# A change to a kernel

A Trainium2 kernel in Tile for eight cores. Each change is traced through the code before it is run; then its result is given, and at the end why.

## The inputs

From the reference program:

~~~python
kernel_name = 'mk_seq_preln_d1_jaxref_r8_88239e'
~~~

The reference program's inputs, by name, type and shape, before any split over the cores:

~~~text
L0_attn_x: bfloat16 [4, 1024, 128]
L0_attn_Wq: bfloat16 [128, 128]
L0_attn_bq: bfloat16 [128]
L0_attn_Wk: bfloat16 [128, 128]
L0_attn_bk: bfloat16 [128]
L0_attn_Wv: bfloat16 [128, 128]
L0_attn_bv: bfloat16 [128]
L0_attn_Wo: bfloat16 [128, 128]
L0_attn_bo: bfloat16 [128]
L0_ffn_ew: bfloat16 [6, 3]
L0_ffn_act_w: bfloat16 [6]
L0_ffn_We: bfloat16 [20, 128, 128]
L0_ffn_be: bfloat16 [20, 128]
L0_ffn_Wq: bfloat16 [6, 128, 128]
L0_ffn_Wk: bfloat16 [6, 128, 128]
L0_ffn_Wv: bfloat16 [6, 128, 128]
L0_ffn_Wo: bfloat16 [6, 128, 128]
L0_ffn_ln_g: bfloat16 [128]
L0_ffn_ln_b: bfloat16 [128]
~~~

## The kernel

This version passes the check below. Parts that the changes do not touch are left out, as marked.

~~~python
from contextlib import ExitStack
import concourse.bass as bass
from concourse import mybir
from concourse.masks import make_identity
F32 = mybir.dt.float32
BF = mybir.dt.bfloat16
AF = mybir.ActivationFunctionType
ALU = mybir.AluOpType
AX = mybir.AxisListType
N_NODE = 6
EQ, EK, EV, IK, IV = [], [], [], [], []
_l = 0
for _c in range(N_NODE):
    _n = min(_c + 1, 5)
    EQ.append(_l + _n - 1)
    EK.append(_l)
    EV.append(_l + _n // 2)
    IK.append(_c - _n)
    IV.append(_c - _n + _n // 2)
    _l += _n
R_BQ, R_BV, R_BO, R_G, R_B = 20, 21, 22, 23, 24
NVEC = 25
N_PT = 6
SHIFT = 40.0 * 8 ** 0.5
BOUND2 = (100.0 ** 2 * 8) / 1.03
class Ring:
    def __init__(self, n):
        self.n, self.hist = n, []
class Slot:
    def __init__(self, ring):
        self.ring, self.freed = ring, None
class Op:
    __slots__ = ("t", "eng", "dur", "fn", "alloc", "free", "mode", "wait", "deps", "succ", "left", "ready", "i", "st", "lane", "alt")
SWITCH, ISSUE = 110, 60
TUNE = dict(E=7.4, EJ=1.1, PV=16.0, PJ=3.7, KV=9.0, VV=10.9, SL=150, MP=2, LP=0, ER=1, FM=3.3, QM=31.9, NO=-6.6, CT=9.4, Q=23.5, OUT=-11.7, SK=1, U=17.0, E0=11.0, EP=0.0, XV=2.3, XA=18.3)
LAT = {"P": 190, "A": 190, "V": 150, "G": 150}
SAME = {"P": 0, "A": 60, "V": 120, "G": 100}
class Plan:
    def __init__(self):
        self.ops, self.writer, self.readers = [], {}, {}
    def op(self, t, eng, dur, fn, r=(), w=(), alloc=(), free=(), mode=None, wait=0, lane=None):
        o = Op()
        o.lane = lane
        o.t, o.eng, o.dur, o.fn, o.alloc, o.free, o.mode, o.wait = t, eng, dur, fn, alloc, free, mode, wait
        o.alt = dict(zip("AV", dur)) if eng == "X" else None
        o.deps, o.succ, o.ready, o.i = set(), [], 0.0, len(self.ops)
        for k in r:
            if k in self.writer:
                o.deps.add(self.writer[k])
            self.readers.setdefault(k, []).append(o)
        for k in w:
            if k in self.writer:
                o.deps.add(self.writer[k])
            o.deps.update(self.readers.pop(k, ()))
            self.writer[k] = o
        o.deps.discard(o)
        self.ops.append(o)
        return o
    def order(self):
        free = {"P": 0.0, "A": 0.0, "V": 0.0, "G": 0.0}
        mode, lanes = None, [0.0, 0.0]
# ... lines 62 to 70 left out
        while len(out) < len(self.ops):
            best = None
            for e, cs in cand.items():
# ... lines 74 to 90 left out
                m = min(x[0] for x in lst)
                def key(x):
                    p = x[1]
                    t = p.t
                    if p.alt:
                        t += TUNE["XV"] if e == "V" else TUNE["XA"]
                    if e == "P":
                        if p.mode != mode:
                            t += TUNE["MP"]
                        elif p.lane is not None and lanes[p.lane] >= lanes[1 - p.lane]:
                            t += TUNE["LP"]
                    return (t, p.i)
# ... lines 103 to 131 left out
            for n in o.succ:
                n.left -= 1
                lat = SAME[o.eng] if n.eng == o.eng else LAT[o.eng]
                n.ready = max(n.ready, end + lat + n.wait)
                if not n.left:
                    for x in "AV" if n.alt else n.eng:
# ... lines 138 to 142 left out
def input_shard_spec():
    return {"L0_attn_x": (("core_a", "core_b"), None, None)}
def kernel(tc, ins, outs):
# ... lines 146 to 151 left out
    with ExitStack() as es:
        const = es.enter_context(tc.sbuf_pool(name="const", bufs=1))
        wk = es.enter_context(tc.sbuf_pool(name="wk", bufs=2))
        ptp = es.enter_context(tc.sbuf_pool(name="ptp", bufs=N_PT))
        psB = es.enter_context(tc.psum_pool(name="psB", bufs=3))
# ... lines 157 to 159 left out
        for key in ("x", 0, 1, 2, "f"):
            for h in range(2):
                rx[key, h] = const.tile([128, 8, 256], BF, name=f"rx{key}_{h}")
# ... lines 163 to 171 left out
        xo = const.tile([128, 4, 128], BF, name="xo")
        xt = const.tile([128, 4, 128], BF, name="xt")
# ... lines 174 to 177 left out
        w0 = const.tile([128, 4, 128], BF, name="w0")
        for i, n in enumerate(("Wq", "Wk", "Wv", "Wo")):
            (nc.scalar, nc.sync)[i % 2].dma_start(out=w0[:, i, :], in_=ins["L0_attn_" + n][:, :])
        vec = const.tile([NVEC, 128], BF, name="vec")
# ... lines 182 to 190 left out
        sc = const.tile([1, 24], BF, name="sc")
        nc.sync.dma_start(out=sc[:, 0:18], in_=ins["L0_ffn_ew"][:, :].flatten().unsqueeze(0))
        nc.sync.dma_start(out=sc[:, 18:24], in_=ins["L0_ffn_act_w"][:].unsqueeze(0))
        We = const.tile([128, 20, 128], BF, name="We")
        nc.sync.dma_start(out=We[:], in_=ins["L0_ffn_We"][:, :, :].rearrange("e i o -> i e o"))
        WF = {}
        for n in ("Wq", "Wk", "Wv", "Wo"):
            WF[n] = const.tile([128, 6, 128], BF, name="F" + n)
# ... lines 199 to 209 left out
        def evac(o, i, bias=None, eng="a"):
            if eng == "v":
                if bias is None:
                    nc.vector.tensor_copy(o, i)
                else:
                    nc.vector.tensor_scalar(o, i, bias, None, op0=ALU.add)
            elif bias is None:
                nc.scalar.activation(o, i, AF.Copy)
            else:
                nc.scalar.activation(o, i, AF.Identity, bias=bias)
        ident = const.tile([128, 128], BF, name="ident")
        make_identity(nc, ident[:])
        mhalf = const.tile([128, 8], F32, name="mhalf")
        nc.gpsimd.memset(mhalf[:], -0.5)
        ones = const.tile([1, 128], BF, name="ones")
# ... lines 225 to 227 left out
        WQ0 = const.tile([128, 16, 32], BF, name="WQ0")
        WK0 = const.tile([128, 16, 32], BF, name="WK0")
        IQ0 = const.tile([128, 16, 32], BF, name="IQ0")
        WVO0 = const.tile([128, 2, 128], BF, name="WVO0")
# ... lines 232 to 235 left out
        def norm_stats(src_list, eps, n):
            mv = wk.tile([128, n, 2], F32, name="mv", tag=f"mv{n}")
            for i, s in enumerate(src_list):
                st = wk.tile([128, 6], F32, name="st", tag="st", bufs=4)
                nc.vector.bn_stats(st[:], s)
                nc.vector.bn_aggr(mv[:, i, :], st[:])
            ve = wk.tile([128, n], F32, name="ve", tag=f"ve{n}")
            nc.gpsimd.tensor_scalar(ve[:], mv[:, :, 1], eps, None, op0=ALU.add)
            rs = wk.tile([128, n], F32, name="rs", tag=f"rs{n}")
            nc.gpsimd.tensor_tensor(rs[:], ve[:], mhalf[:, 0:n], op=ALU.pow)
            return mv, rs
        def pmt(shape, dt=F32):
            return psM.tile(shape, dt, name="pm")
# ... lines 249 to 257 left out
        hT = [const.tile([128, 512], BF, name=f"hT{s}") for s in range(2)]
        sts = [norm_stats([src[:, t, :] for t in range(4)], 1e-5, 4) for src in (xo, xt)]
        kone[8] = const.tile([128, 1], F32, name="kone8")
        nc.vector.tensor_reduce(out=kone[8][:], in_=idv[:, :, 8:9], axis=AX.XY, op=ALU.add)
        mean_w = const.tile([128, 1], BF, name="mean_w")
        nc.vector.memset(mean_w[:], -1.0 / 1024)
        nhm = const.tile([128, 1], F32, name="nhm")
        hTc = [const.tile([128, 512], BF, name=f"hTc{s}") for s in range(2)]
        pmean = psA.tile([128, 1], F32, name="acc")
        pts = []
        for s, src in ((0, xo), (1, xt)):
            mv, rs = sts[s]
            hb = wk.tile([128, 4, 128], BF, name="hb")
            pt = psB.tile([128, 512], BF, name="B")
            pts.append(pt)
            for t in range(4):
                nc.vector.tensor_scalar(
                    hb[:, t, :], src[:, t, :], mv[:, t, 0:1], rs[:, t : t + 1], op0=ALU.subtract, op1=ALU.mult
                )
                nc.tensor.transpose(pt[:, t * 128 : (t + 1) * 128], hb[:, t, :], ident[:])
                nc.tensor.matmul(pmean[:], hb[:, t, :], mean_w[:], start=(s + t == 0), stop=(s == 1 and t == 3))
            evac(hT[s][:], pt[:])
        evac(nhm[:], pmean[:], eng="v")
        for s in range(2):
            evac(hTc[s][:], pts[s][:], bias=nhm[:], eng="v")
        vT = const.tile([128, NVEC], BF, name="vT")
        bQ0 = const.tile([128, 4], F32, name="bQ0")
        bQB = const.tile([128, 4], F32, name="bQB")
        nkone = const.tile([128, 1], F32, name="nkone")
        scb = const.tile([128, 24], F32, name="scb")
        bcs = const.tile([128, 3, 128], F32, name="bcs")
        xb = const.tile([128, 4, 128], F32, name="xb")
        pv = psA.tile([128, NVEC + 1], BF, name="acc")
        nc.tensor.transpose(pv[:, 0:NVEC], vec[:], ident[0:NVEC, 0:NVEC])
        evac(vT[:], pv[:, 0:NVEC], eng="v")
        pb = psA.tile([128, 32], F32, name="acc")
# ... lines 294 to 303 left out
        def op(*a, **k):
            return plan.op(*a, **k)
        RB, RACC, RPM, RPT = Ring(3), Ring(2), Ring(1), Ring(N_PT)
        accb = psA.tile([128, 2, 256], F32, name="acc")
        n_acc = [0]
        def pm_op(t, pe_dur, build, r, w, evacs, ring=None):
            sl = Slot(ring or RPM)
            box = {}
            def pe():
                box["p"] = build()
            p = op(t, "P", pe_dur, pe, r=r, w=[sl], alloc=[sl], mode=128)
            es_ = []
            for i, (eng, dur, fn, r2, w2) in enumerate(evacs):
                e = op(
                    t,
                    eng,
                    dur,
                    (lambda e, fn=fn: fn(box["p"], e)) if eng == "X" else (lambda fn=fn: fn(box["p"])),
                    r=[sl] + list(r2),
                    w=w2,
                    free=[sl] if i == len(evacs) - 1 else [],
                )
                es_.append(e)
                p.deps |= e.deps
            p.deps -= set(es_)
            p.deps.discard(p)
            return box
        def xdur(n, bias):
            return (50 + 0.834 * n + (93 if bias else 0), 66 + 1.042 * n + (60 if bias else 0))
        def ev(n, o, bias, w, r=()):
            return ("X", xdur(n, bias), lambda p, e: evac(o(), p, bias=bias() if bias else None, eng=e), r, w)
        def make_k(t, KT, kn, g, s, WK, src, dk, r):
            def build():
                pk = pmt([128, 512])
                nc.tensor.matmul(pk[:], WK()[:, g * 128 : (g + 1) * 128], src(), start=True, stop=True)
                return pk[:]
# ... lines 340 to 347 left out
        def make_v(t, V, vn, s, H, dk, WV, src, r):
            def build():
                pk = pmt([128, 4, H, dk])
                for t in range(4):
                    nc.tensor.matmul(
                        pk[:, t, :, :].rearrange("p h d -> p (h d)"),
                        src()[:, t * 128 : (t + 1) * 128],
                        WV(),
                        start=True,
                        stop=True,
                    )
                return pk[:]
            pm_op(t, 430, build, r, [], [ev(512, lambda: V[:, 4 * s : 4 * s + 4, :, 0:dk], None, [("V", vn, s)])])
        class Unit:
            def __init__(self, name, dk, G, scale, WQ, bQ, src, KT, kn, V, vn):
                self.name, self.dk, self.G, self.scale = name, dk, G, scale
                self.WQ, self.bQ, self.src = WQ, bQ, src
                self.KT, self.kn, self.V, self.vn = KT, kn, V, vn
                self.QT, self.QM, self.m2 = {}, {}, {}
                self.PT, self.acc = {}, {}
                self.ctx = None
            def q(self, t, gs, r):
                def build():
                    pq = pmt([128, len(gs), 256])
                    for i, g in enumerate(gs):
                        nc.tensor.matmul(
                            pq[:, i, :], self.WQ()[:, g * 128 : (g + 1) * 128], self.src(), start=True, stop=True
                        )
                    return pq
                def out(p, i, g, eng):
                    self.QT[g] = wk.tile([128, 256], BF, name="QT", tag="QT", bufs=10)
                    evac(self.QT[g][:], p[:, i, :], bias=self.bQ()[:, g : g + 1], eng=eng)
                pm_op(
                    t,
                    215 * len(gs),
                    build,
                    r,
                    [],
                    [
                        ("X", xdur(256, 1), lambda p, e, i=i, g=g: out(p, i, g, e), (), [("QT", self.name, g)])
                        for i, g in enumerate(gs)
                    ],
                )
            def s_step(self, t, g, qt, pr, kh):
                dk, nm = self.dk, self.name
                sl = Slot(RB)
                box = {}
                def pe():
                    if g not in self.m2:
                        self.m2[g] = wk.tile([128, 2, 2, 2, 2], F32, name="m2", tag="m2", bufs=6)
                    S = box["S"] = psB.tile([128, 2, 512], F32, name="B")
                    for jj in range(2):
                        j = 2 * pr + jj
                        nc.tensor.matmul(
                            S[:, jj, :],
                            self.QT[g][32 * j : 32 * j + 32, qt * 128 : (qt + 1) * 128],
                            self.KT[32 * j : 32 * j + 32, g, kh * 512 : (kh + 1) * 512],
                            start=True,
                            stop=True,
                            tile_position=(32 * j, 0),
                        )
                op(t, "P", 430, pe, r=[("QT", nm, g), ("K", self.kn, g, kh)], w=[sl], alloc=[sl], mode=32, lane=pr)
                op(
                    t,
                    "V",
                    1131,
                    lambda: nc.vector.reduce_max(self.m2[g][:, kh, qt, pr, :], box["S"][:], axis=AX.X),
                    r=[sl],
                    w=[("m2", nm, g, qt, pr, kh)],
                    free=[sl],
                )
            def fin_max(self, t, g, qt):
                dk, nm = self.dk, self.name
                def f():
                    nc.vector.tensor_reduce(
                        out=mx[dk, g % 2][:, qt, :, dk],
                        in_=self.m2[g][:, :, qt, :, :].rearrange("p k a b -> p (a b) k"),
                        axis=AX.X,
                        op=ALU.max,
                        negate=True,
                    )
                op(
                    t,
                    "V",
                    80,
                    f,
                    r=[("m2", nm, g, qt, b, c) for b in range(2) for c in range(2)],
                    w=[("M", dk, g % 2, qt)],
                )
            def qm(self, t, g, qt, r):
                qs = slice(qt * 128, (qt + 1) * 128)
                def build():
                    M = mx[self.dk, g % 2]
                    pq = pmt([128, 128])
                    nc.tensor.matmul(
                        pq[:], self.WQ()[:, g * 128 : (g + 1) * 128], self.src()[:, qs], start=True, stop=False
                    )
                    nc.tensor.matmul(
                        pq[:], M[:, qt, :, :].rearrange("p j r -> p (j r)"), ident[:], start=False, stop=True
                    )
                    return pq
                def out(p, e):
                    if g not in self.QM:
                        self.QM[g] = wk.tile([128, 256], BF, name="QM", bufs=4)
                    evac(self.QM[g][:, qs], p[:], bias=self.bQ()[:, g : g + 1], eng=e)
# ... lines 453 to 460 left out
            def e_step(self, t, g, qt, pr, kq):
# ... lines 462 to 470 left out
                def pe():
                    if first:
                        self.PT[g, pr].tile = ptp.tile([128, 2, 8, 256], BF, name="PT")
                    ST = box["S"] = psB.tile([128, 2, 512], F32, name="B")
                    for kk in range(4):
                        for jj in range(2):
                            j = 2 * pr + jj
                            kt = 4 * kq + kk
                            nc.tensor.matmul(
                                ST[:, jj, kk * 128 : (kk + 1) * 128],
                                self.KT[32 * j : 32 * j + 32, g, kt * 128 : (kt + 1) * 128],
                                self.QM[g][32 * j : 32 * j + 32, qs],
                                start=True,
                                stop=True,
                                tile_position=(32 * j, 0),
                            )
                def act():
                    nc.scalar.activation(
                        self.PT[g, pr].tile[:, :, 4 * kq : 4 * kq + 4, qs],
                        box["S"][:].rearrange("p j (k q) -> p j k q", k=4),
                        AF.Exp,
                        scale=self.scale,
                    )
# ... lines 494 to 504 left out
                op(t, "A", 904, act, r=[sl], w=[("PT", nm, g, pr, qt, kq)], free=[sl])
            def pv(self, t, g, pr, qt, jj):
                nm = self.name
                first = (pr, qt, jj) == (TUNE["ER"], 0, 0)
                alloc = []
                if first:
                    self.acc[g] = Slot(RACC)
                    alloc = [self.acc[g]]
                def pe():
                    if first:
                        o = accb[:, n_acc[0] % 2, 0 : 8 * (self.dk + 1)]
                        n_acc[0] += 1
                        self.acc[g].tile = o.rearrange("p (a j d) -> p a j d", a=2, j=4)
                    j = 2 * pr + jj
                    for kt in range(8):
                        nc.tensor.matmul(
                            self.acc[g].tile[:, qt, j, :],
                            self.PT[g, pr].tile[:, jj, kt, qt * 128 : (qt + 1) * 128],
                            self.V[:, kt, 4 * g + j, :],
                            start=(kt == 0),
                            stop=(kt == 7),
                        )
# ... lines 527 to 540 left out
            def norm(self, t, g):
                dk, nm = self.dk, self.name
                box = {}
                def f1():
                    acc = self.acc[g].tile
                    rc = box["rc"] = wk.tile([128, 2, 4, 1], F32, name="rc", bufs=4)
                    nc.vector.reciprocal(rc[:], acc[:, :, :, dk : dk + 1])
                def f2():
                    acc = self.acc[g].tile
                    if self.ctx is None:
                        self.ctx = wk.tile([128, 2, 4 * self.G, dk], BF, name="ctx", tag="ctx", bufs=3)
                    nc.vector.tensor_tensor(
                        out=self.ctx[:, :, 4 * g : 4 * g + 4, :],
                        in0=acc[:, :, :, 0:dk],
                        in1=box["rc"][:].to_broadcast([128, 2, 4, dk]),
                        op=ALU.mult,
                    )
# ... lines 558 to 560 left out
            def make_cT(self, t):
                def build():
                    pc = pmt([128, 256], BF)
                    for qt in range(2):
                        nc.tensor.transpose(
                            pc[:, qt * 128 : (qt + 1) * 128],
                            self.ctx[:, qt, :, :].rearrange("p h d -> p (h d)"),
                            ident[:],
                        )
                    return pc
                def out(p, e):
                    self.cT = wk.tile([128, 256], BF, name="cT", bufs=4)
                    evac(self.cT[:], p[:], eng=e)
                pm_op(
                    t,
                    200,
                    build,
                    [("ctx", self.name, g) for g in range(self.G)],
                    [],
                    [("X", xdur(256, 0), out, (), [("cT", self.name)])],
                )
            def attention(self, T0, qr, bounded=False):
                T = TUNE
                for g in range(self.G):
                    t0 = T0 + 8 * g
                    for qt in range(2):
                        for i in range(4):
                            pr, kh = (i % 2, i // 2) if T["SK"] else divmod(i, 2)
                            if not bounded:
                                self.s_step(t0 + 4 * qt + i, g, qt, pr, kh)
                        if not bounded:
                            self.fin_max(t0 - T["FM"], g, qt)
                            self.qm(t0 - T["QM"], g, qt, qr)
                        for i in range(4):
                            pr, kq = divmod(i, 2)
                            if T["SK"]:
                                pr, kq = kq, pr
                            if T["ER"]:
                                pr = 1 - pr
                            e0 = T["E0"] if bounded else T["E"]
                            self.e_step(t0 + 4 * qt + e0 + T["EJ"] * i, g, qt, pr, kq)
                        for pr in (1, 0) if T["ER"] else (0, 1):
                            for jj in range(2):
                                self.pv(
                                    t0 + 4 * qt + T["PV"] + T["PJ"] * (1 - pr if T["ER"] else pr) + jj / 2, g, pr, qt, jj
                                )
                    self.norm(t0 - T["NO"], g)
                self.make_cT(T0 - T["CT"])
        KT0 = const.tile([128, 4, 1024], BF, name="KT0")
        V0 = const.tile([128, 8, 16, 9], BF, name="V0")
        x1 = const.tile([128, 4, 128], F32, name="x1")
        x1b = const.tile([128, 4, 128], F32, name="x1b")
        nT = {}
        for c in range(-1, 5):
            w = 2 if c <= 2 else 1
            nT[c] = [const.tile([128, w, 256], BF, name=f"n{c+1}_{h}") for h in range(2)]
        def nsrc(c, h):
            return nT[c][h][:].rearrange("p a q -> p (a q)")
        def send(t, key, h, src, r):
            op(
                t,
                "G",
                400,
                lambda: cc.remote_dma_broadcast_einops(
                    rx[key, h][:], src(), remote_sem=sem[key, h], repeat="R p f -> S p R f"
                ),
                r=r,
                w=[("sent", key, h)],
            )
        def receive(t, key, h, dst):
            def f():
                cc.wait_inc(sem[key, h], 16, acquire=[rx[key, h][:]])
                nc.gpsimd.tensor_copy(dst(), rx[key, h][:, bass.ds(partner, 1), :].rearrange("p r f -> p (r f)"))
            op(t, "G", 500, f, r=[("sent", key, h)], w=[("nT", key, h, 1)], wait=4500)
        def bias_rows_pe():
            pbo = pmt([128, 3, 128])
# ... lines 637 to 648 left out
        def xb_add():
            nc.gpsimd.tensor_tensor(xb[:], bcs[:, 0:1, :].to_broadcast([128, 4, 128]), xo[:], op=ALU.add)
        for i in range(2):
            mx[8, i] = const.tile([128, 2, 4, 32], BF, name=f"mx8_{i}")
            nc.gpsimd.memset(mx[8, i][:], 0.0)
        nc.gpsimd.memset(V0[:, :, :, 8:9], 1.0)
        for i in range(2):
            mx[16, i] = const.tile([128, 2, 4, 32], BF, name=f"mx16_{i}")
            nc.gpsimd.memset(mx[16, i][:], 0.0)
        kone[16] = const.tile([128, 1], F32, name="kone16")
# ... lines 659 to 675 left out
        for u in U0:
            for g in range(4):
                u.QM[g] = const.tile([128, 256], BF, name=f"Q0_{u.name[1]}_{g}")
        def q0(t, h):
            u = U0[h]
            def build():
                pq = psB.tile([128, 2, 512], F32, name="B")
                pq = pq[:].rearrange("p a (b q) -> p (a b) q", b=2)
                for g in range(4):
                    nc.tensor.matmul(
                        pq[:, g, :], WQ0f[:, g * 128 : (g + 1) * 128], u.src(), start=True, stop=True
                    )
                return pq
            def out(p, g, eng):
                evac(u.QM[g][:], p[:, g, :], bias=bQB[:, g : g + 1], eng=eng)
# ... lines 691 to 702 left out
        def k0(t, g):
            def build():
                pk = psB.tile([128, 2, 512], F32, name="B")
                for s in range(2):
                    nc.tensor.matmul(pk[:, s, :], WK0f[:, g * 128 : (g + 1) * 128], hTc[s][:], start=True, stop=True)
                return pk[:].rearrange("p s k -> p (s k)")
# ... lines 709 to 717 left out
        def v0(t):
            def build():
                pv = psB.tile([128, 2, 512], F32, name="B")
                pv = pv[:].rearrange("p s (t h d) -> p (s t) h d", t=4, d=8)
                for t in range(8):
                    nc.tensor.matmul(
                        pv[:, t, :, :].rearrange("p h d -> p (h d)"),
                        hT[t // 4][:, (t % 4) * 128 : (t % 4 + 1) * 128],
                        WVO0[:, 0, :],
                        start=True,
                        stop=True,
                    )
                return pv
            pm_op(t, 500, build, [], [], [ev(1024, lambda: V0[:, :, :, 0:8], None, [("V", "L0", 0), ("V", "L0", 1)])], ring=RB)
        sq = const.tile([128, 12, 128], F32, name="sq")
        nrm = const.tile([128, 12, 16], F32, name="nrm")
        mqk = const.tile([128, 2], BF, name="mqk")
        mx2 = const.tile([1, 2], F32, name="mx2")
        prod = const.tile([1, 1], F32, name="prod")
        flag = const.tile([1, 1], mybir.dt.int32, name="flag")
        WQc, WKc = WQ0[:, :, 0:8], WK0[:, :, 0:8]
        def bound(t):
            for b, (src, Wc) in enumerate(((0, WQc), (0, WKc), (1, WKc))):
                sl = Slot(RB)
                box = {}
                def pe(src=src, Wc=Wc, b=b, box=box):
                    S = box["S"] = psB.tile([128, 2, 512], F32, name="B")
                    for i in range(4):
                        o = S[:, 0, i * 128 : (i + 1) * 128]
                        h_ = (hTc if b else hT)[src]
                        nc.tensor.matmul(o, h_[:, i * 128 : (i + 1) * 128], Wc, start=True, stop=(b > 0))
                        if b == 0:
                            nc.tensor.matmul(
                                o,
                                ident[0:NVEC, R_BQ : R_BQ + 1].to_broadcast([NVEC, 128]),
                                vec[:],
                                start=False,
                                stop=True,
                            )
                def square(b=b, box=box):
                    nc.scalar.activation(
                        sq[:, 4 * b : 4 * b + 4, :], box["S"][:, 0, :].rearrange("p (a c) -> p a c", a=4), AF.Square
                    )
                op(t, "P", 500, pe, w=[sl], alloc=[sl], mode=128)
                op(t, "A", 478, square, r=[sl], w=[("sq", b)], free=[sl])
                op(
                    t,
                    "V",
                    600,
                    lambda b=b: nc.vector.tensor_reduce(
                        out=nrm[:, 4 * b : 4 * b + 4, :].rearrange("p a h -> p (a h)"),
                        in_=sq[:, 4 * b : 4 * b + 4, :].rearrange("p a (h d) -> p (a h) d", d=8),
                        axis=AX.X,
                        op=ALU.add,
                    ),
                    r=[("sq", b)],
                    w=[("nrm", b)],
                )
            def mxs():
                for i, (lo, hi) in enumerate(((0, 4), (4, 12))):
                    nc.vector.reduce_max(mqk[:, i : i + 1], nrm[:, lo:hi, :].rearrange("p a h -> p (a h)"), axis=AX.X)
            op(t, "V", 330, mxs, r=[("nrm", b) for b in range(3)], w=["mqk"])
            def tr():
                p = pmt([1, 2, 128], BF)
                for i in range(2):
                    nc.tensor.transpose(p[:, i, :], mqk[:, i : i + 1], ident[:])
                return p
            def fin_(p):
                nc.vector.reduce_max(mx2[:], p[:], axis=AX.X)
                nc.vector.tensor_tensor(out=prod[:], in0=mx2[:, 0:1], in1=mx2[:, 1:2], op=ALU.mult)
                nc.vector.tensor_scalar(flag[:], prod[:], BOUND2, None, op0=ALU.is_gt)
            pm_op(t, 100, tr, ["mqk"], [], [("V", 700, fin_, (), ["flag"])])
        def true_max():
            for h in range(2):
                for g in range(4):
                    u = U0[h]
                    m2 = wk.tile([128, 2, 2, 2, 2], F32, name="m2", tag="m2", bufs=6)
                    for qt in range(2):
                        for pr in range(2):
                            for kh in range(2):
                                S = psB.tile([128, 2, 512], F32, name="B")
# ... lines 799 to 809 left out
                    M = mx[8, g % 2]
# ... lines 811 to 827 left out
        def stats_ops(t, u, srcs, eps, r, w):
            def f1():
                u.mv = wk.tile([128, 2, 2], F32, name="mv", tag="mvu", bufs=3)
                u.bst = wk.tile([128, 2, 6], F32, name="bst", bufs=3)
                for i, s in enumerate(srcs()):
                    nc.vector.bn_stats(u.bst[:, i, :], s)
            def f2():
                for i in range(2):
                    nc.vector.bn_aggr(u.mv[:, i, :], u.bst[:, i, :])
            def f3():
                ve = wk.tile([128, 2], F32, name="ve", tag="veu", bufs=3)
                nc.gpsimd.tensor_scalar(ve[:], u.mv[:, :, 1], eps, None, op0=ALU.add)
                u.rs = wk.tile([128, 2], F32, name="rs", tag="rsu", bufs=3)
                nc.gpsimd.tensor_tensor(u.rs[:], ve[:], mhalf[:, 0:2], op=ALU.pow)
# ... lines 842 to 844 left out
        def l0_out(t, h):
            u = U0[h]
            def build():
                po = pmt([128, 2, 128])
                for qt in range(2):
                    nc.tensor.matmul(
                        po[:, qt, :], u.cT[:, qt * 128 : (qt + 1) * 128], WVO0[:, 1, :], start=True, stop=True
                    )
                return po
            def add(p):
                nc.vector.tensor_tensor(
                    out=x1[:, 2 * h : 2 * h + 2, :], in0=p[:], in1=xb[:, 2 * h : 2 * h + 2, :], op=ALU.add
                )
            pm_op(t, 250, build, [("cT", u.name)], [], [("V", 340, add, ["xb"], [("x1", h)])])
            stats_ops(t, u, lambda: [x1[:, 2 * h + i, :] for i in range(2)], 1e-5, [("x1", h)], f"l0{h}")
            def nb():
                u.nb = wk.tile([128, 2, 128], BF, name="nb")
                for i in range(2):
                    nc.vector.tensor_scalar(
                        u.nb[:, i, :],
                        x1[:, 2 * h + i, :],
                        u.mv[:, i, 0:1],
                        u.rs[:, i : i + 1],
                        op0=ALU.subtract,
                        op1=ALU.mult,
                    )
            op(t, "V", 350, nb, r=[f"l0{h}rs", f"l0{h}mv", ("x1", h)], w=[("nb", h)])
            def build2():
                pc = pmt([128, 256], BF)
                for i in range(2):
                    nc.tensor.transpose(pc[:, i * 128 : (i + 1) * 128], u.nb[:, i, :], ident[:])
                return pc[:]
# ... lines 877 to 894 left out
        W = [dict() for _ in range(N_NODE)]
        def prep(c, t, ring=None):
            w = W[c]
            pst = (lambda sh, dt=F32: psB.tile(sh, dt, name="B")) if ring else pmt
            def pool1():
                w["WeS"] = const.tile([128, 3, 128], BF, name=f"WeS{c}")
                for i, e in enumerate((EQ[c], EK[c], EV[c])):
                    nc.gpsimd.tensor_scalar(
                        w["WeS"][:, i, :], We[:, e, :], scb[:, 3 * c + i : 3 * c + i + 1], None, op0=ALU.mult
                    )
            def pool2():
                w["Wo"] = const.tile([128, 128], BF, name=f"WoS{c}")
                nc.gpsimd.tensor_scalar(w["Wo"][:], WF["Wo"][:, c, :], scb[:, 18 + c : 19 + c], None, op0=ALU.mult)
                w["sl"] = wk.tile([128, 2, 8, 32], BF, name="sl", bufs=3)
                nc.gpsimd.memset(w["sl"][:], 0.0)
            def pool3():
                for i, n in enumerate(("Wq", "Wk")):
                    nc.gpsimd.tensor_copy(w["sl"][:, i, :, 0:16], WF[n][:, c, :].rearrange("p (h d) -> p h d", d=16))
                w["bes"] = wk.tile([128, 2], BF, name="bes", bufs=3)
                for i, (e, k) in enumerate(((EQ[c], 3 * c), (EV[c], 3 * c + 2))):
                    nc.gpsimd.tensor_scalar(
                        w["bes"][:, i : i + 1], vT[:, e : e + 1], scb[:, k : k + 1], None, op0=ALU.mult
                    )
# ... lines 918 to 920 left out
            def b1():
                pw = pst([128, 3, 128], BF)
                for i in range(3):
                    nc.tensor.transpose(pw[:, i, :], w["WeS"][:, i, :], ident[:])
                w["WeT"] = wk.tile([128, 3, 128], BF, name="WeT", bufs=3)
                return pw[:]
            pm_op(t + 2, 300, b1, [("WeS", c)], [], [ev(384, lambda: w["WeT"][:], None, [("WeT", c)])], ring=ring)
            def b2():
                pw = pst([128, 2, 256])
                for i in range(2):
                    nc.tensor.matmul(
                        pw[:, i, :],
                        w["WeT"][:, i, :],
                        w["sl"][:, i, :, :].rearrange("p h r -> p (h r)"),
                        start=True,
                        stop=True,
                    )
                w["QK"] = const.tile([128, 2, 256], BF, name=f"WQK{c}")
                return pw[:]
# ... lines 940 to 955 left out
            def e3(pw):
                w["V"] = const.tile([128, 128], BF, name=f"WV{c}")
                evac(w["V"][:], pw[:, 0:128], eng="v")
                w["bQ"] = const.tile([128, 2], F32, name=f"bQn{c}")
                evac(w["bQ"][:], pw[:, 128:130], eng="v")
                w["tv"] = wk.tile([128, 1], BF, name="tv", bufs=3)
                evac(w["tv"][:], pw[:, 130:131], eng="v")
            pm_op(t + 4, 300, b3, [("WeT", c), ("sl", c)], [], [("V", 400, e3, (), [("WV", c), ("bQ", c)])], ring=ring)
            def b4():
                pw = pst([128, 1])
                nc.tensor.matmul(pw[:], w["Wo"][:], w["tv"][:], start=True, stop=True)
                return pw
            def e4(pw):
                w["bN"] = const.tile([128, 1], F32, name=f"bN{c}")
                nc.vector.tensor_tensor(out=w["bN"][:], in0=pw[:], in1=w["bes"][:, 0:1], op=ALU.add)
# ... lines 971 to 973 left out
        b5r = const.tile([1, 128], BF, name="b5r")
        def prep5(t):
            b5 = const.tile([128, 2], BF, name="b5")
            op(t, "V", 80, lambda: nc.vector.tensor_copy(b5[:, 0:1], W[5]["bN"][:]), r=[("bN", 5)], w=["b5"])
            def build():
                p5 = pmt([1, 128], BF)
                nc.tensor.transpose(p5[:], b5[:, 0:1], ident[:])
                return p5[:]
            pm_op(t, 100, build, ["b5"], [], [ev(128, lambda: b5r[:], None, ["b5r"])])
# ... lines 983 to 996 left out
        KTs = [const.tile([128, 2, 1024], BF, name=f"KT_{i}") for i in range(2)]
        Vs = [const.tile([128, 8, 8, 17], BF, name=f"V_{i}") for i in range(2)]
        for v in Vs:
            nc.gpsimd.memset(v[:, :, :, 16:17], 1.0)
        fin = const.tile([128, 4, 128], BF, name="fin")
        def nk(t, c, g, s):
            make_k(
                t,
                KTs[c % 2],
                c % 2,
                g,
                s,
                lambda: W[c]["QK"][:, 1, :],
                lambda: nsrc(IK[c], s),
                16,
                [("QK", c), ("nT", IK[c], s, 0), ("nT", IK[c], s, 1)],
            )
        def nv(t, c, s):
            make_v(
                t,
                Vs[c % 2],
                c % 2,
                s,
                8,
                16,
                lambda: W[c]["V"][:],
                lambda: nsrc(IV[c], s),
                [("WV", c), ("nT", IV[c], s, 0), ("nT", IV[c], s, 1)],
            )
        UN = {}
        for c in range(N_NODE):
            for h in range(2):
                UN[c, h] = Unit(
                    (c, h),
                    16,
                    2,
                    0.25,
                    (lambda c=c: W[c]["QK"][:, 0, :]),
                    (lambda c=c: W[c]["bQ"]),
                    (lambda c=c, h=h: nT[c - 1][h][:, 0, :]),
                    KTs[c % 2],
                    c % 2,
                    Vs[c % 2],
                    c % 2,
                )
        def node_out(t, c, h):
            def build():
                po = pmt([128, 256])
                nc.tensor.matmul(po[:], W[c]["WeS"][:, 0, :], nT[c - 1][h][:, 0, :], start=True, stop=False)
                nc.tensor.matmul(po[:], W[c]["Wo"][:], UN[c, h].cT[:], start=False, stop=True)
                return po[:]
            pm_op(
                t,
                300,
                build,
                [("nT", c - 1, h, 0), ("cT", (c, h)), ("Wo", c)],
                [],
                [ev(256, lambda: nT[c][h][:, 0, :], lambda: W[c]["bN"][:], [("nT", c, h, 0)], [("bN", c)])],
            )
            if c <= 2:
                send(t, c, h, lambda: nT[c][h][:, 0, :], [("nT", c, h, 0)])
                receive(t, c, h, lambda: nT[c][h][:, 1, :])
        def final(t, h):
            c = 5
            u = UN[c, h]
            sl = Slot(RPM)
            def pe():
                q = nT[4][h][:, 0, :]
                po = u.po = pmt([128, 2, 128])
                for i in range(2):
                    ts_ = slice(i * 128, (i + 1) * 128)
                    nc.tensor.matmul(po[:, i, :], q[:, ts_], W[c]["WeS"][:, 0, :], start=True, stop=False)
                    nc.tensor.matmul(po[:, i, :], u.cT[:, ts_], W[c]["Wo"][:], start=False, stop=False)
                    nc.tensor.matmul(po[:, i, :], ones[:], b5r[:], start=False, stop=True)
# ... lines 1071 to 1073 left out
            def f1():
                u.tmp = wk.tile([128, 2, 128], F32, name="tmp")
                for i in range(2):
                    nc.vector.scalar_tensor_tensor(
                        out=u.tmp[:, i, :],
                        in0=u.po[:, i, :],
                        scalar=u.mv[:, i, 0:1],
                        in1=bcs[:, 1, :],
                        op0=ALU.subtract,
                        op1=ALU.mult,
                    )
            def f2():
                for i in range(2):
                    nc.vector.scalar_tensor_tensor(
                        out=f[:, i, :],
                        in0=u.tmp[:, i, :],
                        scalar=u.rs[:, i : i + 1],
                        in1=x1b[:, 2 * h + i, :],
                        op0=ALU.mult,
                        op1=ALU.add,
                    )
# ... lines 1095 to 1097 left out
        def final_store(h):
            cc.wait_inc(sem["f", h], 16, acquire=[rx["f", h][:]])
            rows = out[:, :, :].rearrange("b s d -> (b s) d").rearrange("(r m t p) d -> p m t r d", r=8, m=2, t=2)
            for t in range(2):
                (nc.sync, nc.scalar if h else nc.sync)[t].dma_start(
                    out=rows[:, h, t, :, :], in_=rx["f", h][:, :, t * 128 : (t + 1) * 128]
                )
# ... lines 1105 to 1114 left out
        RB, RACC, RPM, RPT = Ring(3), Ring(2), Ring(1), Ring(N_PT)
# ... lines 1116 to 1129 left out
        def node_kv(c, t):
            for s in range(2):
                for g in range(2):
                    nk(t, c, g, s)
            for s in range(2):
                nv(t + TUNE["VV"], c, s)
        B0 = 64
        for c in range(N_NODE):
            Tc = B0 + 2 * TUNE["U"] * c
            node_kv(c, Tc - TUNE["KV"])
            for h in range(2):
                UN[c, h].q(Tc + TUNE["U"] * h - TUNE["Q"], [0, 1], [("nT", c - 1, h, 0), ("QK", c), ("bQ", c)])
                UN[c, h].attention(Tc + TUNE["U"] * h, [("nT", c - 1, h, 0), ("QK", c), ("bQ", c)])
                if c < 5:
                    node_out(Tc + TUNE["U"] * h - TUNE["OUT"], c, h)
                else:
                    final(Tc + TUNE["U"] * h - TUNE["OUT"], h)
                    op(Tc + 100, "G", 300, lambda h=h: final_store(h), r=[("sent", "f", h)], wait=4500)
        for o in plan.order():
            o.fn()
# ... lines 1150 to 1152 left out
~~~

## The check

Each version is built for the chip and then run in the instruction-level simulator with its race detector on. The run must end, and the outputs must be finite and agree with the reference within bounds. A version can fail by a data race, a semaphore race, a deadlock, NaN or inf, wrong values, a read of memory that it has not written, or a refusal by the build. The simulator fills memory that was never written with NaN and refuses most reads of bytes that still belong to an earlier tile. Tile gives a tile its slot at its first write; tiles of one tag take their slots in the order in which the code first writes them, while other ready work may be reordered; a deadlock over slots is found when the kernel is built.

## Change 1, to the kernel above

~~~diff
--- before.py
+++ after.py
@@ -32,7 +32,8 @@
 class Op:
     __slots__ = ("t", "eng", "dur", "fn", "alloc", "free", "mode", "wait", "deps", "succ", "left", "ready", "i", "st", "lane", "alt")
 SWITCH, ISSUE = 110, 60
-TUNE = dict(E=7.4, EJ=1.1, PV=16.0, PJ=3.7, KV=9.0, VV=10.9, SL=150, MP=2, LP=0, ER=1, FM=3.3, QM=31.9, NO=-6.6, CT=9.4, Q=23.5, OUT=-11.7, SK=1, U=17.0, E0=11.0, EP=0.0, XV=2.3, XA=18.3)
+TUNE = dict(E=7.4, EJ=1.1, PV=17.1, PJ=3.0, KV=9.0, VV=9.4, SL=150, MP=4, LP=0, ER=1, FM=5.1, QM=29.4, NO=22.8, CT=-23.2, Q=3.9, OUT=-17.6, SK=1, PN=2, PG=0.2, KP=0.0, U=16.9, E0=9.1, EP=0.0, XV=25.5, XA=16.3)
+T_PAIRS = ((), (1,), (1, 3), (1, 2, 3), (0, 1, 2, 3))
 LAT = {"P": 190, "A": 190, "V": 150, "G": 150}
 SAME = {"P": 0, "A": 60, "V": 120, "G": 100}
 class Plan:
@@ -267,7 +268,7 @@
         pts = []
         for s, src in ((0, xo), (1, xt)):
             mv, rs = sts[s]
-            hb = wk.tile([128, 4, 128], BF, name="hb")
+            hb = wk.tile([128, 512], BF, name="hb", tag="junk", bufs=2)[:].rearrange("p (t d) -> p t d", t=4)
             pt = psB.tile([128, 512], BF, name="B")
             pts.append(pt)
             for t in range(4):
@@ -366,6 +367,7 @@
                 self.QT, self.QM, self.m2 = {}, {}, {}
                 self.PT, self.acc = {}, {}
                 self.ctx = None
+                self.KP = None
             def q(self, t, gs, r):
                 def build():
                     pq = pmt([128, len(gs), 256])
@@ -416,6 +418,67 @@
                     w=[("m2", nm, g, qt, pr, kh)],
                     free=[sl],
                 )
+            def pm_step(self, t, t2, g, qt, pr):
+                nm = self.name
+                box = {}
+                def m2():
+                    if g not in self.m2:
+                        self.m2[g] = wk.tile([128, 2, 2, 2, 2], F32, name="m2", tag="m2", bufs=6)
+                    return self.m2[g]
+                def pe(i):
+                    S = box[i] = psB.tile([128, 2, 512], F32, name="B")
+                    for jj in range(2):
+                        r0 = 32 * (2 * pr + jj)
+                        nc.tensor.matmul(
+                            S[:, jj, :],
+                            self.QT[g][r0 : r0 + 32, qt * 128 : (qt + 1) * 128],
+                            self.KP[r0 : r0 + 32, i, :],
+                            start=True,
+                            stop=True,
+                            tile_position=(r0, 0),
+                        )
+                def absolute():
+                    box["d"] = wk.tile([128, 2, 512], F32, name="ab", tag="ab", bufs=2)
+                    nc.scalar.activation(box["d"][:], box[1][:], AF.Abs)
+                def reduce():
+                    for jj in range(2):
+                        junk = wk.tile([128, 512], BF, name="junk", tag="junk", bufs=2)
+                        nc.vector.tensor_tensor_reduce(
+                            out=junk[:],
+                            in0=box[0][:, jj, :],
+                            in1=box["d"][:, jj, :],
+                            scale=0.5,
+                            scalar=-3.0e38,
+                            op0=ALU.add,
+                            op1=ALU.max,
+                            accum_out=m2()[:, 0, qt, pr, jj : jj + 1],
+                        )
+                op(
+                    t,
+                    "G",
+                    100,
+                    lambda: nc.gpsimd.memset(m2()[:, 1, qt, pr, :], -3.0e38),
+                    r=[("QT", nm, g)],
+                    w=[("m2", nm, g, qt, pr, 1)],
+                )
+                key = (nm, g, qt, pr)
+                for i in (1, 0):
+                    sl = Slot(RB)
+                    op(
+                        t if i else t2,
+                        "P",
+                        430,
+                        lambda i=i: pe(i),
+                        r=[("QT", nm, g), ("KP", self.kn, i)] + ([] if i else [("Sd",) + key]),
+                        w=[sl] + ([("Sd",) + key] if i else []),
+                        alloc=[sl],
+                        mode=32,
+                        lane=pr,
+                    )
+                    if i:
+                        op(t, "A", 904, absolute, r=[sl], w=[("ab",) + key], free=[sl])
+                    else:
+                        op(t2, "V", 1225, reduce, r=[sl, ("ab",) + key], w=[("m2", nm, g, qt, pr, 0)], free=[sl])
             def fin_max(self, t, g, qt):
                 dk, nm = self.dk, self.name
                 def f():
@@ -586,7 +649,10 @@
                     for qt in range(2):
                         for i in range(4):
                             pr, kh = (i % 2, i // 2) if T["SK"] else divmod(i, 2)
-                            if not bounded:
+                            if self.KP is not None and g == 0 and 2 * qt + pr in T_PAIRS[T["PN"]]:
+                                if kh == 0:
+                                    self.pm_step(t0 + 4 * qt + i, t0 + 4 * qt + i + T["PG"], g, qt, pr)
+                            elif not bounded:
                                 self.s_step(t0 + 4 * qt + i, g, qt, pr, kh)
                         if not bounded:
                             self.fin_max(t0 - T["FM"], g, qt)
@@ -729,7 +795,6 @@
                     )
                 return pv
             pm_op(t, 500, build, [], [], [ev(1024, lambda: V0[:, :, :, 0:8], None, [("V", "L0", 0), ("V", "L0", 1)])], ring=RB)
-        sq = const.tile([128, 12, 128], F32, name="sq")
         nrm = const.tile([128, 12, 16], F32, name="nrm")
         mqk = const.tile([128, 2], BF, name="mqk")
         mx2 = const.tile([1, 2], F32, name="mx2")
@@ -755,8 +820,9 @@
                                 stop=True,
                             )
                 def square(b=b, box=box):
+                    box["q"] = wk.tile([128, 2, 512], F32, name="sq", tag="ab", bufs=2)
                     nc.scalar.activation(
-                        sq[:, 4 * b : 4 * b + 4, :], box["S"][:, 0, :].rearrange("p (a c) -> p a c", a=4), AF.Square
+                        box["q"][:, 0, :].rearrange("p (a c) -> p a c", a=4), box["S"][:, 0, :].rearrange("p (a c) -> p a c", a=4), AF.Square
                     )
                 op(t, "P", 500, pe, w=[sl], alloc=[sl], mode=128)
                 op(t, "A", 478, square, r=[sl], w=[("sq", b)], free=[sl])
@@ -764,9 +830,9 @@
                     t,
                     "V",
                     600,
-                    lambda b=b: nc.vector.tensor_reduce(
+                    lambda b=b, box=box: nc.vector.tensor_reduce(
                         out=nrm[:, 4 * b : 4 * b + 4, :].rearrange("p a h -> p (a h)"),
-                        in_=sq[:, 4 * b : 4 * b + 4, :].rearrange("p a (h d) -> p (a h) d", d=8),
+                        in_=box["q"][:, 0, :].rearrange("p (a d) -> p a d", d=8),
                         axis=AX.X,
                         op=ALU.add,
                     ),
@@ -1023,6 +1089,27 @@
                 lambda: nsrc(IV[c], s),
                 [("WV", c), ("nT", IV[c], s, 0), ("nT", IV[c], s, 1)],
             )
+        KPs = [const.tile([128, 2, 512], BF, name=f"KP_{i}") for i in range(2)]
+        def node_kp(t, c):
+            def neg():
+                W[c]["KN"] = wk.tile([128, 128], BF, name="KN")
+                nc.gpsimd.tensor_scalar(W[c]["KN"][:], W[c]["QK"][:, 1, 0:128], -1.0, None, op0=ALU.mult)
+            op(t, "G", 400, neg, r=[("QK", c), ("KP", c % 2, 1)], w=[("KN", c)])
+            for i in range(2):
+                def build(i=i):
+                    pk = pmt([128, 512])
+                    Wk_ = W[c]["QK"][:, 1, 0:128]
+                    nc.tensor.matmul(pk[:], Wk_, nsrc(IK[c], 0), start=True, stop=False)
+                    nc.tensor.matmul(pk[:], W[c]["KN"][:] if i else Wk_, nsrc(IK[c], 1), start=False, stop=True)
+                    return pk[:]
+                pm_op(
+                    t,
+                    860,
+                    build,
+                    [("QK", c), ("KN", c)] + [("nT", IK[c], a, b) for a in range(2) for b in range(2)],
+                    [],
+                    [ev(512, lambda i=i: KPs[c % 2][:, i, :], None, [("KP", c % 2, i)])],
+                )
         UN = {}
         for c in range(N_NODE):
             for h in range(2):
@@ -1039,6 +1126,8 @@
                     Vs[c % 2],
                     c % 2,
                 )
+                if c > 0 and TUNE["PN"]:
+                    UN[c, h].KP = KPs[c % 2]
         def node_out(t, c, h):
             def build():
                 po = pmt([128, 256])
@@ -1137,6 +1226,8 @@
         for c in range(N_NODE):
             Tc = B0 + 2 * TUNE["U"] * c
             node_kv(c, Tc - TUNE["KV"])
+            if c > 0 and TUNE["PN"]:
+                node_kp(Tc - TUNE["KV"] + TUNE["KP"], c)
             for h in range(2):
                 UN[c, h].q(Tc + TUNE["U"] * h - TUNE["Q"], [0, 1], [("nT", c - 1, h, 0), ("QK", c), ("bQ", c)])
                 UN[c, h].attention(Tc + TUNE["U"] * h, [("nT", c - 1, h, 0), ("QK", c), ("bQ", c)])
~~~

### Trace

1. Hunks in order.
 - `TUNE`: new priorities, plus `PN=2, PG=0.2, KP=0.0`. `T_PAIRS` is new.
 - `hb`: becomes a [128,512] BF tile of tag `junk`, bufs 2, viewed as (t d).
 - `Unit.__init__`: `self.KP = None`.
 - `pm_step`: new. Uses psB tag `B`, `ab` (F32 [128,2,512], bufs 2), `junk`, `m2`, one GpSimd memset, Abs on ScalarE, `tensor_tensor_reduce` on VectorE.
 - `attention`: branch to `pm_step`.
 - `sq`: the const tile is removed and becomes a tile of tag `ab`.
 - `node_kp`: new. Uses `KPs` (two [128,2,512] BF), `KN` (wk, bufs 2), one `pm` bank.
 - `UN[c,h].KP` is set for c > 0, and `node_kp` is called in the node loop.

2. TUNE keys. Printed uses are E, EJ, PV, PJ, KV, VV, MP, LP, ER, FM, QM, NO, CT, Q, OUT, SK, U, E0, XV, XA, and the new PN, PG, KP. All are in the new dict; SL and EP remain too. The `t` values only set priority: `order` emits an operation after `n.left` reaches 0, so a producer's closure runs before its consumer's. The slot part of `order` is left out.

3. Which steps are replaced? `T_PAIRS[2]` is (1, 3). With SK=1, `pr, kh = (i % 2, i // 2)`. For g=0, qt=0: i=0 (pr 0) takes `s_step`; i=1 (pr 1, kh 0) takes `pm_step`; i=2 takes `s_step`; i=3 (pr 1, kh 1) matches the outer `if` and does nothing. For qt=1, 2·1+1=3 does the same. g=1 keeps `s_step`. L0 units and node 0 have `KP` None. `fin_max` reads keys `("m2", nm, g, qt, b, c)` in the order pr, kh: `pm_step` writes `(qt, pr, 1)` by memset and `(qt, pr, 0)` by reduce, so every key has a writer.

4. Are the m2 bytes all written? `fin_max` reads `self.m2[g][:, :, qt, :, :]`, eight floats per qt. For pr=1 the memset fills `[:, 1, qt, 1, :]` with -3e38 and the reduce fills `[:, 0, qt, 1, 0]` and `[..., 1]`. For pr=0 two `reduce_max` calls fill kh 0 and 1. Whichever closure runs first creates the tile through `if g not in self.m2`, and the others reuse it. Complete.

5. Arithmetic. `KP[:,0]` is Wk·n0 + Wk·n1, and `KP[:,1]` is Wk·n0 + (-Wk)·n1, where n0 and n1 are the two 512-key halves. `box[0]` holds q·(k0+k1) and `box[1]` q·(k0-k1). Then 0.5·(sum + |difference|) is max(q·k0, q·k1), and the max over 512 columns covers 1024 keys. Does KP's bf16 rounding hurt? The result is a softmax shift: it enters `qm` as a bf16 row, and the same shift reaches numerator and denominator. A small error there cancels. Does KP lack a bias that KT has? `make_k`'s evacuation is left out; `pm_step` needs only a bound close to the true score maximum, and a shift row meets the query's own row `dk`, which is filled through `M` only in `qm`, not in `q`.

6. Operand legality. Abs reads PSUM and writes SBUF F32. The Trainium skill's ScalarE page lists abs as a cheap function present in every set. The reduce takes `in0` from PSUM and `in1` from SBUF; the PSUM page allows at most one tensor input from PSUM on VectorE, which explains the copy through `ab`. `accum_out` is F32 [128,1] while `junk` is bf16 and is never read. The memset and `neg` on GpSimd touch SBUF only. The exact scaling order inside `tensor_tensor_reduce` is not printed; 0.5 on the sum is the only reading that fits its arguments.

7. PE shapes and banks. `S[:, jj, :]` is 512 F32, one bank per jj; r0 for pr=1 is 64 and 96, two row tiles in two different banks, as the PSUM page's collision rule wants. In `node_kp`, `pk` is one bank: start=True then start=False, stop=True in one closure, so no other group opens in between. `nsrc(IK[c], ·)`: IK for c=1..5 is -1, -1, -1, -1, 0, all with w=2, giving 512 columns. `W[c]["QK"][:, 1, 0:128]` is the g=0 part, the only g used.

8. KN and KP reuse. `neg` for c=3 reads `("KP", 1, 1)`, whose writer is node 1's evacuation, after node 1's use of KN. So the third KN tile is first written after the first one's readers were emitted; two slots suffice. KP's next writer depends on every `pm_step` reader of the same `(“KP”, kn, i)` key, and `p.deps |= e.deps` carries that to PE.

9. Could `ab` deadlock? The plan does not model its two slots. Unit (c+1,h) needs `("nT", c, h, 0)` and thus all of unit (c,h), so at most two units run, with two pairs each: four Abs outputs outstanding at worst. Suppose Abs 3 and 4 wait for `ab`. They pin two of the three `B` slots. The third slot likely still serves later `B` tiles in order, including `S0` of pair 1, since S0 needs only `("Sd",)` and its slot. Reduce 1 then frees `ab` 1 and Abs 3 goes. No cycle forms. The gap `PG=0.2` also keeps S0 just behind S1.

10. Could `m2` run out? By the same chain, two units times g in {0,1} gives four live tiles against bufs=6, even with memsets issued as soon as QT is ready.

11. `sq` in `ab`: three tiles of 512 floats used in `[:, 0, :]`. `box["q"]` is made in `square` and bound by `box=box` in the lambda. `p (a d) -> p a d` with d=8 gives 64 groups; the output is 4·16=64, index a·16+h as before. The third square waits for the first tensor_reduce, which `("sq", 0)` has ready. `hb` views: `hb[:, t, :]` is [128,128] as before; both `hb` tiles are written before any `junk`.

12. Space. Added: `ab` 8192, KPs 4096, KN 512. Removed: sq 6144. `hb` stays 2048 in total. Net growth is 6656 bytes per partition. The large printed tiles (rx 40960, PT 49152, and the rest) come to roughly 200 KiB of about 208 before this, so the margin is thin.

13. GpSimd order. New memsets and `neg` share the queue with `send` and `receive`; every core runs the same plan order, and each memset's `r` names only QT, so the new work likely adds no cycle between cores.

14. Weighing. No printed line gives a certain fault. The riskiest new access is reduce reading `box["d"]` beside `box[0]`; it is closed by `r=[sl, ("ab",) + key]` with the Abs writing that key, and by step 9 for slots. Left over are SBUF space and the builder's view of `tensor_tensor_reduce`. The forecast is a pass, with a build refusal as the main alternative.

Verdict before the run: it passes the check (chance of passing: 77 in 100).

### Result

The version passed the check.

## Why change 1 passed

A near version deadlocked:

~~~text
concourse.bass_interp.DeadlockException: Deadlock detected!
Tile KN_1353 (needed by I-1354, InstTensorScalarPtr from kernel.py::1096) is waiting for a slot of tag 'KN' (without tag= or offset=, a tile's tag is its name) of pool 'wk' (bufs=2); all of that tag's slots are held by KN_1058, KN_1200.
If the tiles on a line above must be live at the same time, raise bufs= for their tag or give some of them another tag.
Core 0, ins I-1494, InstTensorScalarPtr from kernel.py::1096 deadlocked waiting for instruction I-1354, InstTensorScalarPtr from kernel.py::1096 to start in instruction I-1494
[cut]
~~~

From that version to this one:

~~~diff
--- before.py
+++ after.py
@@ -1095,5 +1095,5 @@
                 W[c]["KN"] = wk.tile([128, 128], BF, name="KN")
                 nc.gpsimd.tensor_scalar(W[c]["KN"][:], W[c]["QK"][:, 1, 0:128], -1.0, None, op0=ALU.mult)
-            op(t, "G", 400, neg, r=[("QK", c)], w=[("KN", c)])
+            op(t, "G", 400, neg, r=[("QK", c), ("KP", c % 2, 1)], w=[("KN", c)])
             for i in range(2):
                 def build(i=i):
~~~

The place most easily broken is `W[c]["KN"] = wk.tile([128, 128], BF, name="KN")`: five nodes each make one such tile, and `wk` gives the tag two slots. `Plan` does not model these slots, because `neg` has no `alloc`. Only data keys hold it back.

The line that keeps it right is `r=[("QK", c), ("KP", c % 2, 1)]`. For c=1 and c=2 that key has no writer yet, so two tiles may be made at once. For c=3 the writer is node 1's evacuation, which follows the matmul `W[c]["KN"][:] if i`, the only reader of node 1's tile. For c=4 and c=5 it is the evacuation of node 2 and node 3. A third tile is thus emitted only after an earlier tile's last reader.

The near version read only `("QK", c)`, so `neg` could run as soon as weights were ready. Its message shows this: `KN_1353` waits while `KN_1058` and `KN_1200` hold both slots, and I-1494, from the same source line, waits for I-1354. Likely the matmuls that would release the slots stood behind this work; the printed part of the message does not name them.

The deciding rule, slots given at first write in code order, comes from the check's statement; the message shows the two slots held and the third tile waiting. The near version produced no program for a chip.

The trace in hindsight. The forecast was right. Step 9 is inexact where it says S0 "needs only `("Sd",)` and its slot", while its `r` also names `("QT", nm, g)` and `("KP", self.kn, i)`, and for S0 that second key is not the one S1 waited for. Step 8 decided it: "`neg` for c=3 reads `("KP", 1, 1)`, whose writer is node 1's evacuation", so "two slots suffice". That is the line the near version lacked. Step 14 nevertheless ranked the `ab` read as riskiest, not `KN`.

Step 5 leaned on the left-out evacuation in `make_k`. Step 6 guessed the scaling order of `tensor_tensor_reduce`. Step 9 relied on the third `B` slot still serving later tiles while two Abs wait. Step 12 did not form the total. The pass settles for the check that the build accepts the operand and the space, that values agree and that `ab` does not deadlock; the chip was not run.

To carry over. When a change adds a rotating tile inside a planned, reordered schedule, check that the write of tile n + bufs depends on the last reader of tile n, or that this reader does not stand behind that write. A dependency on its input data alone lets it run ahead of the slots.
